# A change to a kernel

A Trainium2 kernel in raw Bass for eight cores. Each change is traced through the code before it is run; then its result is given, and at the end why.

## The inputs

From the reference program:

~~~python
kernel_name = 'mk_seq_preln_d1_jaxref_1024_b41d9e'
def setup_inputs(seed: int = 0):
    np.random.seed(seed)
    _w = jnp.asarray
    def _L0_attn_setup():
        import jax, jax.numpy as jnp
        import numpy as np
        BLOCK = 1024
        def _block_cumsum_flat(x):
            shape = x.shape
            flat = x.reshape(-1, BLOCK)
            y = jnp.cumsum(flat, axis=-1)
            return y.reshape(shape)
        key = jax.random.key(seed)
        k1, k2, k3 = jax.random.split(key, 3)
        b, s, h = (8, 4096, 1024)
        x = jax.random.normal(k1, (b, s, h), dtype=jnp.float32)
        bound = 1.0 / np.sqrt(h)
        W = jax.random.uniform(k2, (h, h), dtype=jnp.float32, minval=-bound, maxval=bound)
        bias = jax.random.uniform(k3, (h,), dtype=jnp.float32, minval=-bound, maxval=bound)
        return {'x': x, 'W': W, 'bias': bias}
    _L0_attn_in = _L0_attn_setup()
    def _L0_ffn_setup():
        import jax, jax.numpy as jnp
        import numpy as np
        D_IN, D_HID = (1024, 4096)
        def _ternary(key, shape):
            return jax.random.randint(key, shape, -1, 2).astype(jnp.float32)
        def _tlin(x, w, s):
            return jnp.einsum('bsi,oi->bso', x, w) * s
        key = jax.random.key(seed)
        ks = jax.random.split(key, 12)
        inv = lambda fan: 1.0 / np.sqrt(fan).astype(np.float32)
        return {'x': jax.random.normal(ks[0], (4, 2048, D_IN), dtype=jnp.float32), 'w1_w': _ternary(ks[1], (D_HID, D_IN)), 'w1_s': jax.random.uniform(ks[2], (D_HID,), dtype=jnp.float32) * inv(D_IN), 'w2_w': _ternary(ks[3], (D_HID, D_IN)), 'w2_s': jax.random.uniform(ks[4], (D_HID,), dtype=jnp.float32) * inv(D_IN), 'h1_w': _ternary(ks[5], (D_HID, D_HID)), 'h1_s': jax.random.uniform(ks[6], (D_HID,), dtype=jnp.float32) * inv(D_HID), 'h2_w': _ternary(ks[7], (D_HID, D_HID)), 'h2_s': jax.random.uniform(ks[8], (D_HID,), dtype=jnp.float32) * inv(D_HID), 'w3_w': _ternary(ks[9], (D_IN, D_HID)), 'w3_s': jax.random.uniform(ks[10], (D_IN,), dtype=jnp.float32) * inv(D_HID)}
    _L0_ffn_in = _L0_ffn_setup()
    _d = {
        "L0_attn_x": _L0_attn_in["x"],
        "L0_attn_W": _L0_attn_in["W"],
        "L0_attn_bias": _L0_attn_in["bias"],
        "L0_ffn_w1_w": _L0_ffn_in["w1_w"],
        "L0_ffn_w1_s": _L0_ffn_in["w1_s"],
        "L0_ffn_w2_w": _L0_ffn_in["w2_w"],
        "L0_ffn_w2_s": _L0_ffn_in["w2_s"],
        "L0_ffn_h1_w": _L0_ffn_in["h1_w"],
        "L0_ffn_h1_s": _L0_ffn_in["h1_s"],
        "L0_ffn_h2_w": _L0_ffn_in["h2_w"],
        "L0_ffn_h2_s": _L0_ffn_in["h2_s"],
        "L0_ffn_w3_w": _L0_ffn_in["w3_w"],
        "L0_ffn_w3_s": _L0_ffn_in["w3_s"],
    }
    _x0 = _d["L0_attn_x"]
    _d["L0_attn_x"] = jax.random.normal(jax.random.fold_in(jax.random.key(seed), 1), (8, 2048, 1024), dtype=_x0.dtype)
    del _x0
    return _d
~~~

## The kernel

This version passes the check below. Parts that the changes do not touch are left out, as marked.

~~~python
import numpy as np
import ml_dtypes
import concourse.bass as bass
import concourse.mybir as mybir
from contextlib import ExitStack
from concourse.bass_utils import run_bass_kernel_spmd
BF16NP = ml_dtypes.bfloat16
F32 = mybir.dt.float32
BF16 = mybir.dt.bfloat16
AF = mybir.ActivationFunctionType
ALU = mybir.AluOpType
ADD, SUB, MUL = ALU.add, ALU.subtract, ALU.mult
P = 128
C = 1024
HT = 512
NCH = 2
TPC = NCH * C
ND = 8
INV_D = 1.0 / 1024.0
# ... lines 20 to 31 left out
def opener(n, p):
    return (OPENS_FIRST if first(n) else OPENS)[p]
# ... lines 34 to 56 left out
for _c, _first in ((0, dict(B11=1, B21=8, B22=3, B12=2, T1=2, T3=0, T2=5, T4=6, X=4, XT=7)),
                   (1, dict(B11=1, B21=2, B22=3, B12=8, T1=8, T3=4, T2=7, T4=6, X=5, XT=0))):
    PLACES[_c, "h1"] = dict(_first, free=(_first["X"], _first["XT"]))
    for _l, _n in (("h1", "h2"), ("h2", "w3")):
# ... lines 61 to 68 stand in the diff
T_NO = {}
for _t in (1, 2, 3, 4):
    _n = 0
    for _c in range(NCH):
        for _l in range(3):
            for _k in ((8, 16) if _t == 4 else [p[1] for p in H1_PARTS[_c].values()] if _l == 0 else H23_PARTS[_t]):
                _n += 1
                T_NO[_t, _c, _l, _k] = _n
# ... lines 77 to 94 stand in the diff
        return nc.dram_tensor(name, shape, dt, kind="ExternalInput").ap()
    xT = din("xT", [1024, TPC])
    wT = din("wT", [1024, 1024])
# ... lines 98 to 106 left out
    biasr = din("biasr", [1, 1024])
    ones_d = din("ones", [P, P], BF16)
    outT = nc.dram_tensor("outT", [1024, TPC], F32, kind="ExternalOutput").ap()
    x1d = nc.dram_tensor("x1d", [1024, TPC], F32, kind="Internal").ap()
# ... lines 111 to 120 stand in the diff
            return ec(nc.semaphore(name))
        sl = [sb("sl%d" % i, 8192, BF16) for i in range(9)]
# ... lines 123 to 129 stand in the diff
        sh1_sb = sb("sh1_sb", 32, F32)
# ... lines 131 to 141 stand in the diff
        s_st12 = [sem("s_st12_%d" % i) for i in range(2)]
        s_st22 = [sem("s_st22_%d" % i) for i in range(2)]
        s_b12 = [sem("s_b12_%d" % i) for i in range(2)]
        s_b22 = [sem("s_b22_%d" % i) for i in range(2)]
# ... lines 146 to 154 stand in the diff
        v_uD = sem("v_uD")
# ... lines 156 to 165 stand in the diff
        def x_t(c, i):
            return f32(sl[2 * c + i // 4], 4096 * (i % 4), C)
        def w_raw(i):
            return f32(sl[4 + i // 4], 4096 * (i % 4), C)
        def w_cum(i):
            return sl[6][:, i * C:(i + 1) * C]
        def xbf(c, i):
            return sl[7 + c][:, i * C:(i + 1) * C]
# ... lines 174 to 195 stand in the diff
        def blk(q, b):
            return raw[q % 2][:, b * 2048:(b + 1) * 2048]
        def ssum(k):
            return sums[:, {1: 0, 2: 1, 4: 2}[k] * 2048: {1: 0, 2: 1, 4: 2}[k] * 2048 + 2048]
# ... lines 200 to 203 left out
        def x_blk(c, i, h, k0=0, k1=4):
            t = sl[PLACES[c, "h1"]["X"]]
# ... lines 206 to 233 left out
        def stage12(k):
            return tmp[:, 256 * (k % 2): 256 * (k % 2) + 256].bitcast(BF16)
        def stage22(k):
            return tmp[:, 512 + 256 * (k % 2): 512 + 256 * (k % 2) + 256].bitcast(BF16)
        q_h, s1_h, u2_h = tmp[:, 1024:1536], tmp[:, 3072:3584], tmp[:, 3584:4096]
        x11, x12, x21, x22 = (tmp[:, 512 * j: 512 * j + 512] for j in range(4))
        s1a, s1b, u2_o, q_o = (tmp[:, 2048 + 512 * j: 2560 + 512 * j] for j in range(4))
        def bank(key):
            return ps[CHAIN_AT[key] % 4]
        def bank_of(n, p):
            return bank(("P", n, opener(n, p)))
# ... lines 245 to 256 stand in the diff
            if p == 5:
                return v_c12, n + 1
# ... lines 259 to 280 stand in the diff
            def spill(n, k):
                c, i = divmod(n, NU)
                j = (i - 16) % 16
                m = hidden_upto(n)
                if j < 15:
                    e.wait_ge(a_c22, m)
                    e.dma_start(out=sp22[:, j * HT:(j + 1) * HT], in_=stage22(k)).then_inc(s_st22[k % 2], 16)
                    e.wait_ge(a_c12, m + 2 * pairs_upto(n))
                    e.dma_start(out=sp12[:, j * HT:(j + 1) * HT], in_=stage12(k)).then_inc(s_st12[k % 2], 16)
                    return
                nxt = NEXT[layer_of(i)]
                done = 15 * (m // 16)
                for t in range(2):
                    e.wait_ge(s_st12[t], 16 * ((done + 1 - t) // 2))
                e.wait_ge(s_pe, PE_AT["P", n, 1])
                for t, (k0, k1) in enumerate(SPILL_PARTS):
                    e.dma_start(out=opnd(c, nxt, "B12", k0, k1), in_=sp12[:, k0 * HT:k1 * HT]).then_inc(s_b12[t], 16)
                for t in range(2):
                    e.wait_ge(s_st22[t], 16 * ((done + 1 - t) // 2))
                e.wait_ge(s_pe, PE_AT["P", n, 6])
                for t, (k0, k1) in enumerate(SPILL_PARTS):
                    e.dma_start(out=opnd(c, nxt, "B22", k0, k1), in_=sp22[:, k0 * HT:k1 * HT]).then_inc(s_b22[t], 16)
            k = 0
            for c in range(NCH):
# ... lines 305 to 316 left out
                for j in range(4):
# ... lines 318 to 332 left out
                    if j == 0 and c == 0:
                        e.wait_ge(s_xnst, 16)
                        e.wait_ge(s_pe, PE_AT["P", NU - 5, 4])
                        e.dma_start(out=sl[PLACES[1, "h1"]["X"]][:, :], in_=xnd).then_inc(s_xnld, 16)
# ... lines 337 to 345 left out
        def _(e):
            def load(q, b):
                c, g = divmod(q, NQ)
                src, r = (w12, g) if g < 8 else (h1w, g - 8) if g < 24 else (h2w, g - 24) if g < 40 else (w3w, g - 40)
                r = 4 * r + b
                e.dma_start(out=blk(q, b), in_=src[r * P:(r + 1) * P, :]).then_inc(s_w[q % 2][b], 16)
            def refill(q):
                if q + 2 >= NCH * NQ:
# ... lines 354 to 356 left out
                load(q + 2, 2)
                load(q + 2, 0)
                e.wait_ge(s_pe, PE_AT["P", n, 3])
# ... lines 360 to 377 stand in the diff
                    if n == 0:
                        e.wait_ge(s_x1[0], 128)
                        e.wait_ge(s_x1[1], 128)
                    e.wait_ge(v_c22, doubled(n))
                    e.wait_ge(a_c12, hidden_upto(n) + 2 * pairs_upto(n))
                    for h, name in enumerate(("B12", "B22")):
                        e.tensor_tensor(opnd(c, "h1", name, p), half(gate1, h), half(c22_big, h), MUL).then_inc(g_u1, 1)
                    e.wait_ge(v_c21, doubled(n))
                    for h, name in enumerate(("B11", "B21")):
                        e.tensor_tensor(opnd(c, "h1", name, p), half(gate0, h), half(c21_big, h), MUL).then_inc(g_u0, 1)
# ... lines 388 to 391 left out
        @block.tensor
        def _(e):
# ... lines 394 to 424 stand in the diff
                m.then_inc(s_pe, 1)
            def weights_ready(n, p):
# ... lines 427 to 431 left out
            def chain_ready(n, p):
                if p == opener(n, p):
# ... lines 434 to 446 left out
            def first_layer(c, pr):
                n = NU * c + pr
                q = group_of(n)
                for p in ORDER:
                    weights_ready(n, p)
                    chain_ready(n, p)
                    if pr == 0 and p in (1, 2, 3):
                        if c == 0:
                            e.wait_ge(v_xn, ND)
# ... lines 456 to 465 left out
            def operand_ready(n, p, k):
# ... lines 467 to 471 left out
                elif l == 0:
                    if k in (0, 15):
                        if p in (1, 2, 3):
                            e.wait_ge(g_u1 if p == 3 else g_u0, 2 * (16 * c + max(k + 1, 15)))
# ... lines 476 to 495 left out
            def unit(n):
                c, i = divmod(n, NU)
                q = group_of(n)
                for p in order_of(n):
                    weights_ready(n, p)
                    chain_ready(n, p)
                    for k in range(16):
                        if first(n):
                            operand_ready(n, p, k)
                        opens = p == opener(n, p) or (first(n) and p in SECOND_BANK)
                        m = e.matmul(one_bank(n, p), lhs(q, p)[:, k * P:(k + 1) * P],
# ... lines 507 to 566 stand in the diff
                if k == 1:
                    if q:
# ... lines 569 to 572 left out
                elif k == 2:
# ... lines 574 to 577 left out
                    e.tensor_tensor(ssum(2), ssum(1), blk(q, 0), SUB).then_inc(v_S[2], 1)
                elif k == 3:
                    e.wait_ge(v_S[1], q + 1)
                    e.wait_ge(w[0], 16 * (q // 2 + 1))
                    e.tensor_tensor(blk(q, 2), blk(q, 0), blk(q, 2), SUB).then_inc(v_S[3], 1)
                else:
# ... lines 584 to 587 left out
                    e.tensor_tensor(ssum(4), blk(q, 1), ssum(2), SUB).then_inc(v_S[4], 1)
            def x_sums(c):
                if c == 0:
                    e.wait_ge(v_xn, 8)
                else:
                    e.wait_ge(s_xnld, 16)
                e.tensor_tensor(x_sum3(c, 3), x_blk(c, 1, 1), x_blk(c, 0, 1), SUB).then_inc(v_X[3], 1)
                e.wait_ge(v_X[3], c + 1)
                e.tensor_tensor(x_sum3(c, 2), x_sum3(c, 3), x_blk(c, 0, 0), ADD).then_inc(v_X[2], 1)
                e.tensor_tensor(x_blk(c, 0, 1), x_blk(c, 0, 1), x_blk(c, 0, 0), SUB).then_inc(v_X[1], 1)
                e.wait_ge(v_X[2], c + 1)
                e.tensor_tensor(x_sum3(c, 4), x_blk(c, 1, 0), x_sum3(c, 2), SUB).then_inc(v_X[4], 1)
            def t3(c, layer, k0, k1):
                e.tensor_tensor(opnd(c, layer, "T3", k0, k1), opnd(c, layer, "B22", k0, k1),
                                opnd(c, layer, "B12", k0, k1), SUB).then_inc(v_T[3], 1)
# ... lines 603 to 606 left out
            def t1(c, layer, k0, k1):
                e.tensor_tensor(opnd(c, layer, "T1", k0, k1), opnd(c, layer, "B12", k0, k1),
                                opnd(c, layer, "B11", k0, k1), SUB).then_inc(v_T[1], 1)
            def t4(c, l):
                layer = ("h1", "h2", "w3")[l]
                for k0, k1 in ((0, 8), (8, 16)):
                    e.tensor_tensor(opnd(c, layer, "T4", k0, k1), opnd(c, layer, "B21", k0, k1),
                                    opnd(c, layer, "T2", k0, k1), SUB).then_inc(v_T[4], 1)
            def scale2(pr, h):
                return s2_sb[:, 2 * pr + h: 2 * pr + h + 1]
            def first_layer(c, pr):
# ... lines 618 to 628 left out
                for h in range(2):
                    e.scalar_tensor_tensor(half(q_big(c), h), half(D, h), scale2(pr, h), half(s1s_big(c), h),
                                           MUL, ADD).then_inc(v_q, 1)
# ... lines 632 to 638 left out
                if n:
                    e.wait_ge(g_u1, 2 * pairs_upto(n - 1))
# ... lines 641 to 643 left out
                for h in range(2):
                    e.scalar_tensor_tensor(half(c22_big, h), half(B, h), scale2(pr, h), half(q_big(c), h),
                                           MUL, ADD).then_inc(v_c22, 1)
# ... lines 647 to 650 left out
                if n:
                    e.wait_ge(g_u0, 2 * pairs_upto(n - 1))
                for h in range(2):
                    e.scalar_tensor_tensor(half(c21_big, h), half(B, h), scale2(pr, h), half(s1s_big(c), h),
                                           MUL, ADD).then_inc(v_c21, 1)
                if pr == 15:
                    weight_sum(group_of(n) + 1, 4)
                    weight_sum(group_of(n) + 1, 3)
                if pr in H1_PARTS[c]:
                    hidden_sums(c, *H1_PARTS[c][pr])
                if pr == 15:
                    hidden_sums(c, *H1_PARTS[c][16])
            def hidden_sums(c, k0, k1):
                e.wait_ge(g_u1, 2 * (16 * c + k1))
# ... lines 665 to 671 stand in the diff
            def hidden(n):
                c, i = divmod(n, NU)
# ... lines 674 to 750 left out
            def outputs(n):
# ... lines 752 to 782 left out
                e.scalar_tensor_tensor(x22, B, sb_, x22, MUL, ADD).then_inc(v_c22, 1)
                e.wait_ge(s_pe, PE_AT["P", n, 3])
                e.wait_ge(v_r12, outs_upto(n))
                e.scalar_tensor_tensor(x12, D, sa, x12, MUL, ADD).then_inc(v_c12, 1)
                e.wait_ge(s_pe, PE_AT["P", n, 4])
                e.wait_ge(v_r21, outs_upto(n))
                e.scalar_tensor_tensor(x21, B, sb_, x21, MUL, ADD).then_inc(v_c21, 1)
                if c == 0 and j == 1:
                    x_sums(1)
            def outputs_first(n):
# ... lines 793 to 800 left out
                e.scalar_tensor_tensor(u2_o, B, sa, s1a, MUL, ADD).then_inc(v_u2, 1)
                e.wait_ge(s_rx[1], w)
                e.scalar_tensor_tensor(x12, D, sa, x12, MUL, ADD).then_inc(v_uD, 1)
# ... lines 804 to 807 left out
                e.scalar_tensor_tensor(x11, A, sa, x11, MUL, ADD).then_inc(e_c11, 1)
# ... lines 809 to 813 left out
                e.scalar_tensor_tensor(x12, D2, sa, x12, MUL, ADD).then_inc(v_c12, 1)
                e.wait_ge(s_rx[3], w)
                e.scalar_tensor_tensor(x22, D2, sb_, x22, MUL, ADD).then_inc(v_r22, 1)
                e.wait_ge(s_pe, PE_AT["P", n, 7])
                e.scalar_tensor_tensor(q_o, B, sb_, s1b, MUL, ADD).then_inc(v_q, 1)
# ... lines 819 to 823 left out
                weight_sum(q + 1, 1)
                weight_sum(q + 1, 2)
# ... lines 826 to 834 stand in the diff
            e.tensor_tensor_scan(bsum, ones_row[0:1, :], brow, 0.0, MUL, ADD).then_inc(v_bsum, 1)
            for i in range(ND):
# ... lines 837 to 886 stand in the diff
                    if i in (16, 32):
                        hidden_first(n)
# ... lines 889 to 893 left out
                        outputs(n)
        @block.scalar
# ... lines 896 to 917 stand in the diff
                e.wait_ge(s_pe, PE_AT["P", n, 1])
                if n:
                    e.wait_ge(v_u2, n)
                    e.wait_ge(v_c21, doubled(n - 1))
                e.activation(s1_big(c), A[:, :], AF.Copy).then_inc(a_s1, 1)
                for h in range(2):
                    e.activation(half(s1s_big(c), h), half(A, h), AF.Copy,
                                 scale=s2_sb[:, 2 * pr + h: 2 * pr + h + 1]).then_inc(a_s1s, 1)
# ... lines 926 to 933 stand in the diff
                e.wait_ge(v_c12, n + 1)
                if n:
                    e.wait_ge(g_u1, 2 * pairs_upto(n - 1))
                for h in range(2):
                    e.activation(half(gate1, h), half(u2_big(c), h), AF.Silu,
                                 scale=s1_sb[:, 2 * pr + h: 2 * pr + h + 1]).then_inc(a_c12, 1)
            def hidden(n, k):
# ... lines 941 to 945 left out
                lo, hi = sh[:, j:j + 1], sh[:, 16 + j:17 + j]
# ... lines 947 to 949 left out
                e.activation(s1_h, A, AF.Copy).then_inc(a_s1, 1)
                e.wait_ge(s_pe, PE_AT["P", n, 2])
                e.activation(opnd(c, nxt, "B11", j), A, AF.Gelu, scale=lo).then_inc(e_c11, 1)
                e.wait_ge(v_c22, doubled(n))
                if i == 16:
                    e.wait_ge(g_u0, 32 * (c + 1))
                if j < 15 and k >= 2:
                    e.wait_ge(s_st22[k % 2], 16 * (k // 2))
                e.activation(stage22(k) if j < 15 else opnd(c, nxt, "B22", 15), q_h, AF.Gelu, scale=hi).then_inc(a_c22, 1)
# ... lines 959 to 961 left out
                e.activation(stage12(k) if j < 15 else opnd(c, nxt, "B12", 15), u2_h, AF.Gelu, scale=lo).then_inc(a_c12, 1)
                e.wait_ge(v_c21, doubled(n))
                e.activation(opnd(c, nxt, "B21", j), s1_h, AF.Gelu, scale=hi).then_inc(a_c21, 1)
            def outputs(n):
                j = n % NU - 48
                A = one_bank(n, 1)
                e.wait_ge(s_pe, PE_AT["P", n, 1])
                e.wait_ge(v_c21, doubled(n - 1))
# ... lines 970 to 1005 stand in the diff
                for i in range(48, NU):
                    outputs(NU * c + i)
    return nc
_NC_CACHE = None
def kernel(L0_attn_x, L0_attn_W, L0_attn_bias,
# ... lines 1011 to 1028 left out
    shared = dict(wT=wT, w12=w12, h1w=h1w, h2w=h2w, w3w=w3w,
                  s1c=col(L0_ffn_w1_s, 32), s2c=col(L0_ffn_w2_s, 32),
                  sh1c=col(L0_ffn_h1_s, 32), sh2c=col(L0_ffn_h2_s, 32), s3c=col(L0_ffn_w3_s, 8),
                  biasr=asc(np.asarray(L0_attn_bias, np.float32).reshape(1, 1024)),
# ... lines 1033 to 1045 left out
~~~

## The check

Each version is built for the chip and then run in the instruction-level simulator with its race detector on. The run must end, and the outputs must be finite and agree with the reference within bounds. A version can fail by a data race, a semaphore race, a deadlock, NaN or inf, wrong values, a read of memory that it has not written, or a refusal by the build. The simulator fills memory that was never written with NaN and refuses most reads of bytes that still belong to an earlier tile. The race detector takes semaphore waits and drains, with what follows from them, as order. Queue order serves between TensorE's matmuls and transposes, except in the row-tile case below; on another engine it does not order a compute instruction's write after an earlier compute instruction's read, whatever the distance. It also counts as data races, when nothing orders them, two engines on one PSUM bank and 32-partition quadrant, reads included; two matmuls from different row tiles of one tiling mode into one bank and quadrant; and two Pool instructions in which different Q7 cores both read or both write the same 16 partitions, the cores being counted from each operand's start partition. A wait on an engine's compute instruction covers its earlier compute instructions. Most reads of SBUF or PSUM bytes last written under another tensor's name are refused, padding included.

## Change 1, to the kernel above

~~~diff
--- before.py
+++ after.py
@@ -61,8 +61,8 @@
         _o = PLACES[_c, _l]
         PLACES[_c, _n] = dict(B11=_o["free"][0], B21=_o["free"][1], B12=_o["B11"], T1=_o["B11"], B22=_o["T2"],
                               T3=_o["T1"], T2=_o["B21"], T4=_o["T3"], free=(_o["B22"], _o["T4"]))
-H1_PARTS = ({7: (0, 2), 8: (2, 4), 9: (4, 6), 10: (6, 8), 11: (8, 10), 12: (10, 12), 13: (12, 13), 14: (13, 14),
-             15: (14, 15), 16: (15, 16)},
+H1_PARTS = ({8: (0, 2), 9: (2, 4), 10: (4, 6), 11: (6, 8), 12: (8, 10), 13: (10, 12), 14: (12, 13), 15: (13, 15),
+             16: (15, 16)},
             {pr: (pr - 1, pr) for pr in range(1, 17)})
 SPILL_PARTS = ((0, 8), (8, 15))
 H23_PARTS = {3: (8, 15, 16), 2: (8, 16), 1: (16,)}
@@ -77,18 +77,22 @@
 NEXT = {"w12": "h1", "h1": "h2", "h2": "w3"}
 RHS = {1: "B11", 2: "B21", 3: "B22", 4: "T4", 5: "T1", 6: "T2", 7: "T3"}
 def tensor_order():
-    def sums(k, c):
-        return [("S", k, c), ("SS", k, c)]
-    out = sums(1, 0) + [("H", 0, o) for o in range(6)] + sums(1, 1) + [("H", 0, 6), ("H", 0, 7)]
-    out += [("H", 1, o) for o in range(4)] + sums(2, 0) + [("H", 1, o) for o in range(4, 8)]
+    def norm(k, c):
+        return [("LN", k, c, 0), ("LN", k, c, 1)]
+    out = [("BIAS",), ("LN", 1, 0, 0), ("H0", 0), ("H0", 1), ("LN", 1, 0, 1), ("H0", 2)] + [("H", 0, o) for o in range(6)]
+    out += norm(1, 1) + [("H", 0, 6), ("H", 0, 7), ("H", 1, 0), ("H", 1, 1)] + norm(2, 0)
+    out += [("H", 1, o) for o in range(2, 8)]
     for n in range(NCH * NU):
         out += [("P", n, p) for p in order_of(n)]
-        if n == 0:
-            out += sums(2, 1)
+        if n == 1:
+            out += norm(2, 1)
     return out
 PE_AT = {k: i + 1 for i, k in enumerate(tensor_order())}
-CHAINS = [k for k in tensor_order() if k[0] != "P" or opener(k[1], k[2]) == k[2]]
+CHAINS = [k for k in tensor_order() if k[0] not in ("P", "H") or (k[0] == "H" and k[1:] not in ((0, 0), (0, 1), (0, 2)))
+          or (k[0] == "P" and opener(k[1], k[2]) == k[2])]
 CHAIN_AT = {k: i for i, k in enumerate(CHAINS)}
+for _o in range(3):
+    CHAIN_AT["H", 0, _o] = CHAIN_AT["H0", _o]
 def build_nc():
     nc = bass.Bass("TRN2", target_bir_lowering=False)
     def din(name, shape, dt=F32):
@@ -111,10 +115,8 @@
     xnd = nc.dram_tensor("xnd", [P, 8192], BF16, kind="Internal").ap()
     sp12 = nc.dram_tensor("sp12", [P, 8192], BF16, kind="Internal").ap()
     sp22 = nc.dram_tensor("sp22", [P, 8192], BF16, kind="Internal").ap()
-    bcum = nc.dram_tensor("bcum", [1, 1024], F32, kind="Internal").ap()
     with ExitStack() as stack:
         ec = stack.enter_context
-        ec(nc.allow_non_contiguous_dma(reason="the bias as columns, 4 KB once"))
         def sb(name, n, dt):
             return ec(nc.sbuf_tensor(name, [P, n], dt))
         def sem(name):
@@ -123,7 +125,6 @@
         raw = [sb("raw%d" % i, 8192, BF16) for i in range(2)]
         sums = sb("sums", 3 * 2048, BF16)
         tmp = sb("tmp", 4096, F32)
-        mean = sb("mean", HT, F32)
         ones_sb = sb("ones_sb", P, BF16)
         s1_sb = sb("s1_sb", 32, F32)
         s2_sb = sb("s2_sb", 32, F32)
@@ -131,11 +132,12 @@
         sh2_sb = sb("sh2_sb", 32, F32)
         s3_sb = sb("s3_sb", 8, F32)
         bias_sb = sb("bias_sb", 8, F32)
-        cst = sb("cst", 2, F32)
+        cst = sb("cst", 3, F32)
         ps = [ec(nc.psum_tensor("ps%d" % i, [P, C], F32)) for i in range(4)]
-        s_const, s_brow, s_bout, s_bias = sem("s_const"), sem("s_brow"), sem("s_bout"), sem("s_bias")
+        s_const, s_brow = sem("s_const"), sem("s_brow")
         s_wl = [sem("s_wl%d" % i) for i in range(ND)]
-        s_xl = [[sem("s_xl%d_%d" % (c, i)) for i in range(ND)] for c in range(NCH)]
+        s_x0l = [[sem("s_x0l%d_%d" % (h, i)) for i in range(ND)] for h in range(2)]
+        s_x1l = [sem("s_x1l%d" % i) for i in range(ND)]
         s_x1 = [sem("s_x1_%d" % c) for c in range(NCH)]
         s_xnst, s_xnld = sem("s_xnst"), sem("s_xnld")
         s_w = [[sem("s_w%d_%d" % (i, b)) for b in range(4)] for i in range(2)]
@@ -146,9 +148,9 @@
         s_rx = [sem("s_rx%d" % i) for i in range(4)]
         s_out = [sem("s_out%d" % i) for i in range(4)]
         s_pe = sem("s_pe")
-        v_set, v_bsum, v_wcum = sem("v_set"), sem("v_bsum"), sem("v_wcum")
-        v_xbf, v_mean, v_msq, v_sum, v_var = sem("v_xbf"), sem("v_mean"), sem("v_msq"), sem("v_sum"), sem("v_var")
-        v_xc, v_t, v_xb2, v_rbf, v_xn = sem("v_xc"), sem("v_t"), sem("v_xb2"), sem("v_rbf"), sem("v_xn")
+        v_set, v_bsum, v_wcum, v_bias = sem("v_set"), sem("v_bsum"), sem("v_wcum"), sem("v_bias")
+        v_xbf, v_var, v_xc, v_xn = sem("v_xbf"), sem("v_var"), sem("v_xc"), sem("v_xn")
+        v_t, v_x1 = sem("v_t"), sem("v_x1")
         v_S = {k: sem("v_S%d" % k) for k in (1, 2, 3, 4)}
         v_T = {k: sem("v_T%d" % k) for k in (1, 2, 3, 4)}
         v_X = {k: sem("v_X%d" % k) for k in (1, 2, 3, 4)}
@@ -156,10 +158,11 @@
         v_u2, v_q, v_c22, v_c12, v_c21 = sem("v_u2"), sem("v_q"), sem("v_c22"), sem("v_c12"), sem("v_c21")
         v_r12, v_r21, v_r22 = sem("v_r12"), sem("v_r21"), sem("v_r22")
         e_c11 = sem("e_c11")
-        a_sq, a_ln, a_exp, a_xb = sem("a_sq"), sem("a_ln"), sem("a_exp"), sem("a_xb")
+        a_sq, a_cast, a_mbf, a_msq = sem("a_sq"), sem("a_cast"), sem("a_mbf"), sem("a_msq")
+        a_ln, a_exp = sem("a_ln"), sem("a_exp")
         a_s1, a_s1s = sem("a_s1"), sem("a_s1s")
         a_c22, a_c12, a_c21 = sem("a_c22"), sem("a_c12"), sem("a_c21")
-        g_x1, g_u0, g_u1 = sem("g_x1"), sem("g_u0"), sem("g_u1")
+        g_u0, g_u1 = sem("g_u0"), sem("g_u1")
         block = ec(nc.Block())
         def f32(t, lo, n):
             return t[:, lo // 2: lo // 2 + 2 * n].bitcast(F32)
@@ -174,22 +177,21 @@
         def xb2(c, i):
             return sl[4 + c][:, i * C:(i + 1) * C]
         def sq(k, c, i):
-            t = sl[0] if (k, c) == (2, 1) else raw[1]
+            t = {(1, 0): raw[1], (1, 1): raw[0], (2, 0): raw[1], (2, 1): sl[0]}[k, c]
             return t[:, i * C:(i + 1) * C]
         def half(ap, h):
             return ap[:, h * HT:(h + 1) * HT]
-        def r1(c):
-            return tmp[:, c * C:(c + 1) * C]
-        def t_tmp(c, o):
-            if o % 2 == 0:
-                return tmp[:, 2048:3072]
-            return f32(sl[5], 0, C) if c == 0 else f32(sl[7], 12288, C)
-        msq = tmp[:, 3072:3584]
-        mbf = tmp[:, 3584:4096].bitcast(BF16)
-        r2 = (f32(sl[7], 0, HT), f32(sl[7], 12288, HT))
-        rbf = (sl[7][:, 1024:2048], sl[7][:, 7168:8192])
-        def var2(c, h):
-            return r2[c] if h == 0 else msq
+        def msq(k, c, h):
+            return f32(sl[8], 8192 + 2048 * h, HT) if (k, c) == (2, 1) else tmp[:, 2048 + 512 * h: 2560 + 512 * h]
+        def var(k, c, h):
+            if (k, c) == (2, 1):
+                return f32(sl[8], 12288 + 2048 * h, HT)
+            lo = C * (k == 1 and c == 1) + HT * h
+            return tmp[:, lo:lo + HT]
+        def root1(c):
+            return tmp[:, C * c: C * c + C]
+        mbf = tmp[:, 3072:3584].bitcast(BF16)
+        rbf = (tmp[:, 3584:4096].bitcast(BF16), sl[7][:, 7168:8192])
         ones_row = sums[:, 0:C]
         brow = sums[0:1, 2048:4096].bitcast(F32)
         bsum = sums[0:1, 4096:6144].bitcast(F32)
@@ -245,12 +247,14 @@
         def one_bank(n, p):
             return half(bank_of(n, p), 1 if first(n) and p in SECOND_BANK else 0)
         def read_out(key):
-            if key[0] == "S":
-                return v_mean, ln_no(key[1], key[2], 1)
-            if key[0] == "SS":
-                return v_var, ln_no(key[1], key[2], 1)
+            if key[0] == "BIAS":
+                return v_bias, 1
+            if key[0] == "LN":
+                return v_var, ln_no(*key[1:])
+            if key[0] == "H0":
+                return v_x1, key[1] + 1
             if key[0] == "H":
-                return v_t, 8 * key[1] + key[2] + 1
+                return v_x1, 8 * key[1] + key[2] + 1
             n, p = key[1], key[2]
             if p == 1:
                 return e_c11, doubled(n)
@@ -259,22 +263,28 @@
             if p == 3:
                 return v_c22, doubled(n)
             return v_c21, doubled(n)
+        def xbf_no(c, h, i):
+            return 16 + i + 1 if c else 8 * h + i + 1
+        def sq_no(k, c, h, i):
+            return 8 * h + i + 1 if (k, c) == (1, 0) else 8 + 8 * (2 * (k - 1) + c) + i + 1
+        def xc_no(k, c, h, i):
+            return 8 * h + i + 1 if (k, c) == (1, 0) else 8 + 8 * (2 * (k - 1) + c) + i + 1
         def ln_no(k, c, h):
             return 2 * {(1, 0): 0, (1, 1): 1, (2, 0): 2, (2, 1): 3}[k, c] + h + 1
         @block.sync
         def _(e):
+            e.dma_start(out=brow, in_=biasr).then_inc(s_brow, 16)
             for i in range(ND):
                 e.dma_start(out=w_raw(i), in_=wT[i * P:(i + 1) * P, :]).then_inc(s_wl[i], 16)
+            for h in range(2):
+                for i in range(ND):
+                    e.dma_start(out=half(x_t(0, i), h), in_=xT[i * P:(i + 1) * P, h * HT:(h + 1) * HT]
+                                ).then_inc(s_x0l[h][i], 16)
+            for i in range(ND):
+                e.dma_start(out=x_t(1, i), in_=xT[i * P:(i + 1) * P, C:2 * C]).then_inc(s_x1l[i], 16)
             for c in range(NCH):
                 for i in range(ND):
-                    e.dma_start(out=x_t(c, i), in_=xT[i * P:(i + 1) * P, c * C:(c + 1) * C]).then_inc(s_xl[c][i], 16)
-            e.wait_ge(v_bsum, 1)
-            e.dma_start(out=bcum, in_=bsum).then_inc(s_bout, 16)
-            e.wait_ge(s_bout, 16)
-            e.dma_start(out=bias_sb[:, :], in_=bcum.rearrange("a (t p) -> p (a t)", p=P)).then_inc(s_bias, 16)
-            for c in range(NCH):
-                for i in range(ND):
-                    e.wait_ge(g_x1, ND * c + i + 1)
+                    e.wait_ge(v_x1, ND * c + i + 1)
                     e.dma_start(out=x1d[i * P:(i + 1) * P, c * C:(c + 1) * C], in_=x_t(c, i)).then_inc(s_x1[c], 16)
             e.wait_ge(v_xn, 16)
             e.dma_start(out=xnd, in_=sl[5][:, :]).then_inc(s_xnst, 16)
@@ -360,18 +370,12 @@
                 load(q + 2, 1)
                 e.wait_ge(s_pe, PE_AT["P", n, 4])
                 load(q + 2, 3)
-            e.wait_ge(s_xl[0][ND - 1], 16)
+            e.wait_ge(s_pe, PE_AT["LN", 1, 1, 1])
             for b in (2, 3, 0, 1):
                 load(0, b)
-            for c in range(NCH):
-                for o in range(ND):
-                    e.wait_ge(v_t, ND * c + o + 1)
-                    e.wait_ge(a_xb, ND * c + o + 1)
-                    e.tensor_tensor(x_t(c, o), x_t(c, o), t_tmp(c, o), ADD).then_inc(g_x1, 1)
-                    if c == 1 and o == 4:
-                        e.wait_ge(s_pe, PE_AT["SS", 2, 0])
-                        for b in (2, 3, 0, 1):
-                            load(1, b)
+            e.wait_ge(s_pe, PE_AT["LN", 2, 0, 1])
+            for b in (2, 3, 0, 1):
+                load(1, b)
             for c in range(NCH):
                 for p in range(16):
                     n = NU * c + p
@@ -394,31 +398,40 @@
             def wait_banks(key):
                 if CHAIN_AT[key] >= 4:
                     e.wait_ge(*read_out(CHAINS[CHAIN_AT[key] - 4]))
-            def stats(k, c):
-                wait_banks(("S", k, c))
-                if (k, c) == (1, 0):
+            def bias_columns():
+                e.wait_ge(v_bsum, 1)
+                for t in range(ND):
+                    m = e.matmul(bank(("BIAS",))[:, t:t + 1], bsum[:, t * P:(t + 1) * P], cst[0:1, 2:3], start=True, stop=True)
+                m.then_inc(s_pe, 1)
+            def norm(k, c, h):
+                key = ("LN", k, c, h)
+                wait_banks(key)
+                if (k, c, h) == (1, 0, 0):
                     e.wait_ge(s_const, 96)
                 for i in range(ND):
+                    if k == 1:
+                        e.wait_ge(v_xbf, xbf_no(c, h, i))
+                    else:
+                        e.wait_ge(a_cast, ND * c + i + 1)
                     src = xbf(c, i) if k == 1 else xb2(c, i)
-                    e.wait_ge(v_xbf if k == 1 else v_xb2, ND * c + i + 1)
-                    for h in range(2):
-                        m = e.matmul(half(bank(("S", k, c)), h), ones_sb[:, :], half(src, h),
-                                     start=(i == 0), stop=(i == ND - 1))
+                    e.matmul(half(bank(key), 0), ones_sb[:, :], half(src, h), start=(i == 0), stop=(i == ND - 1))
+                    e.wait_ge(a_sq, sq_no(k, c, h, i))
+                    m = e.matmul(half(bank(key), 1), ones_sb[:, :], half(sq(k, c, i), h), start=(i == 0), stop=(i == ND - 1))
                 m.then_inc(s_pe, 1)
-                wait_banks(("SS", k, c))
+            def attn_half(c, o, h):
+                if c == 0 and o == 0 and h == 0:
+                    e.wait_ge(v_wcum, ND)
                 for i in range(ND):
-                    e.wait_ge(a_sq, ND * (2 * (k - 1) + c) + i + 1)
-                    for h in range(2):
-                        m = e.matmul(half(bank(("SS", k, c)), h), ones_sb[:, :], half(sq(k, c, i), h),
-                                     start=(i == 0), stop=(i == ND - 1))
+                    if o == 0:
+                        e.wait_ge(v_xc, xc_no(1, c, h, i))
+                    m = e.matmul(half(bank(("H", c, o)), h), w_cum(i)[:, o * P:(o + 1) * P], half(xbf(c, i), h),
+                                 start=(i == 0), stop=(i == ND - 1))
                 m.then_inc(s_pe, 1)
             def attn(c, o):
                 wait_banks(("H", c, o))
-                if c == 0 and o == 0:
-                    e.wait_ge(v_wcum, ND)
                 for i in range(ND):
                     if o == 0:
-                        e.wait_ge(v_xc, ND * c + i + 1)
+                        e.wait_ge(v_xc, xc_no(1, c, 1, i))
                     for h in range(2):
                         m = e.matmul(half(bank(("H", c, o)), h), w_cum(i)[:, o * P:(o + 1) * P], half(xbf(c, i), h),
                                      start=(i == 0), stop=(i == ND - 1))
@@ -507,60 +520,68 @@
                                      opnd(c, layer_of(i), RHS[p], k),
                                      start=(opens and k == 0), stop=(k == 15), skip_group_check=True)
                     m.then_inc(s_pe, 1)
-            stats(1, 0)
-            for o in range(6):
+            bias_columns()
+            norm(1, 0, 0)
+            for o in range(3):
+                if o == 2:
+                    norm(1, 0, 1)
+                wait_banks(("H0", o))
+                attn_half(0, o, 0)
+            for o in range(3):
+                attn_half(0, o, 1)
+            for o in range(3, 6):
                 attn(0, o)
-            stats(1, 1)
+            norm(1, 1, 0)
+            norm(1, 1, 1)
             attn(0, 6)
             attn(0, 7)
-            for o in range(4):
-                attn(1, o)
-            stats(2, 0)
-            for o in range(4, 8):
+            attn(1, 0)
+            attn(1, 1)
+            norm(2, 0, 0)
+            norm(2, 0, 1)
+            for o in range(2, 8):
                 attn(1, o)
             for c in range(NCH):
                 for pr in range(16):
                     first_layer(c, pr)
-                    if c == 0 and pr == 0:
-                        stats(2, 1)
+                    if c == 0 and pr == 1:
+                        norm(2, 1, 0)
+                        norm(2, 1, 1)
                 for i in range(16, NU):
                     unit(NU * c + i)
         @block.vector
         def _(e):
-            def mean_of(k, c):
-                for h in range(2):
-                    j = ln_no(k, c, h)
-                    e.wait_ge(s_pe, PE_AT["S", k, c])
-                    e.tensor_scalar_mul(mean[:, :], half(bank(("S", k, c)), h), INV_D).then_inc(v_mean, 1)
-                    e.wait_ge(v_mean, j)
-                    e.tensor_copy(half(mbf, h), mean[:, :]).then_inc(v_sum, 1)
-                    e.tensor_tensor(msq, mean[:, :], mean[:, :], MUL).then_inc(v_msq, 1)
-                    e.wait_ge(v_msq, j)
-                    e.wait_ge(s_pe, PE_AT["SS", k, c])
-                    e.scalar_tensor_tensor(half(r1(c), h) if k == 1 else var2(c, h), half(bank(("SS", k, c)), h),
-                                           INV_D, msq, MUL, SUB).then_inc(v_var, 1)
-                e.wait_ge(v_sum, ln_no(k, c, 1))
+            def variance(k, c, h):
+                e.wait_ge(a_msq, ln_no(k, c, h))
+                e.scalar_tensor_tensor(var(k, c, h), half(bank(("LN", k, c, h)), 1), INV_D, msq(k, c, h), MUL, SUB
+                                       ).then_inc(v_var, 1)
+            def cast(c, i, h):
+                e.wait_ge(s_x0l[h][i] if c == 0 else s_x1l[i], 16)
+                if c == 0:
+                    e.tensor_copy(half(xbf(0, i), h), half(x_t(0, i), h)).then_inc(v_xbf, 1)
+                else:
+                    e.tensor_copy(xbf(1, i), x_t(1, i)).then_inc(v_xbf, 1)
+            def center_half(i, h):
+                e.wait_ge(a_mbf, ln_no(1, 0, h))
+                e.tensor_sub(half(xbf(0, i), h), half(xbf(0, i), h), half(mbf, h)).then_inc(v_xc, 1)
             def center(k, c, i):
                 t = xbf(c, i) if k == 1 else xb2(c, i)
+                e.wait_ge(a_mbf, ln_no(k, c, 1))
                 e.tensor_sub(t, t, mbf).then_inc(v_xc, 1)
             def scaled(c, i):
-                e.wait_ge(v_xc, 16 + 8 * c + i + 1)
+                e.wait_ge(a_exp, ln_no(2, c, 1))
+                e.wait_ge(v_xc, xc_no(2, c, 1, i))
                 e.tensor_mul(xb2(c, i), xb2(c, i), rbf[c]).then_inc(v_xn, 1)
-            def root(c):
-                for h in range(2):
-                    e.wait_ge(a_exp, ln_no(2, c, h))
-                    e.tensor_copy(half(rbf[c], h), var2(c, h)).then_inc(v_rbf, 1)
-                e.wait_ge(v_rbf, 2 * c + 2)
-            def weighted(c, o):
+            def residual(c, o):
+                h = bank(("H", c, o))
                 e.wait_ge(s_pe, PE_AT["H", c, o])
-                if o < 2:
+                if o == 0:
                     e.wait_ge(a_exp, ln_no(1, c, 1))
-                if ND * c + o >= 2:
-                    e.wait_ge(g_x1, ND * c + o - 1)
-                e.tensor_tensor(t_tmp(c, o), bank(("H", c, o))[:, :], r1(c), MUL).then_inc(v_t, 1)
-            def cast2(c, o):
-                e.wait_ge(g_x1, ND * c + o + 1)
-                e.tensor_copy(xb2(c, o), x_t(c, o)).then_inc(v_xb2, 1)
+                    e.wait_ge(a_sq, sq_no(1, c, 1, ND - 1))
+                    e.wait_ge(v_xbf, xbf_no(c, 1, ND - 1))
+                e.tensor_tensor(h[:, :], h[:, :], root1(c), MUL).then_inc(v_t, 1)
+                e.wait_ge(v_t, ND * c + o + 1)
+                e.scalar_tensor_tensor(x_t(c, o), h[:, :], bias_sb[:, o:o + 1], x_t(c, o), ADD, ADD).then_inc(v_x1, 1)
             def weight_sum(q, k):
                 w = s_w[q % 2]
                 n = last_unit(q - 1) if q else None
@@ -665,7 +686,7 @@
                 e.wait_ge(g_u0, 2 * (16 * c + k1))
                 if k0 == 0 and c == 0:
                     e.wait_ge(s_xnst, 16)
-                    e.wait_ge(s_pe, PE_AT["SS", 2, 1])
+                    e.wait_ge(s_pe, PE_AT["LN", 2, 1, 1])
                 t3(c, "h1", k0, k1)
                 t2(c, "h1", k0, k1, T_NO[3, c, 0, k1])
                 t1(c, "h1", k0, k1)
@@ -826,9 +847,9 @@
                 e.wait_ge(s_pe, PE_AT["P", n, 4])
                 e.wait_ge(v_r21, outs_upto(n))
                 e.scalar_tensor_tensor(x21, B2, sb_, x21, MUL, ADD).then_inc(v_c21, 1)
-            e.wait_ge(s_const, 96)
             e.memset(cst[:, 0:1], EPS)
             e.memset(cst[:, 1:2], -0.5)
+            e.memset(cst[:, 2:3], 1.0)
             e.memset(ones_row, 1.0).then_inc(v_set, 1)
             e.wait_ge(v_set, 1)
             e.wait_ge(s_brow, 16)
@@ -837,50 +858,63 @@
                 e.wait_ge(s_wl[i], 16)
                 e.tensor_tensor_scan(w_cum(i), ones_row, w_raw(i), 0.0, MUL, ADD).then_inc(v_wcum, 1)
             for i in range(ND):
-                e.wait_ge(s_xl[0][i], 16)
-                e.tensor_copy(xbf(0, i), x_t(0, i)).then_inc(v_xbf, 1)
-            mean_of(1, 0)
+                cast(0, i, 0)
+            e.wait_ge(s_pe, PE_AT["BIAS",])
+            e.tensor_copy(bias_sb[:, :], bank(("BIAS",))[:, 0:ND]).then_inc(v_bias, 1)
+            for i in range(2):
+                cast(0, i, 1)
             for i in range(ND):
-                center(1, 0, i)
+                center_half(i, 0)
+            variance(1, 0, 0)
+            for i in range(2, ND):
+                cast(0, i, 1)
+            for i in range(3):
+                cast(1, i, 0)
             for i in range(ND):
-                e.wait_ge(s_xl[1][i], 16)
-                e.tensor_copy(xbf(1, i), x_t(1, i)).then_inc(v_xbf, 1)
+                center_half(i, 1)
+            variance(1, 0, 1)
+            for i in range(3, ND):
+                cast(1, i, 0)
+            e.wait_ge(v_bias, 1)
+            for o in range(6):
+                residual(0, o)
+            for i in range(ND):
+                center(1, 1, i)
+            for h in range(2):
+                variance(1, 1, h)
+            residual(0, 6)
+            residual(0, 7)
+            residual(1, 0)
+            residual(1, 1)
             e.wait_ge(v_wcum, ND)
-            for o in range(ND):
-                weighted(0, o)
-                if o >= 1:
-                    cast2(0, o - 1)
-                if o == 5:
-                    mean_of(1, 1)
-                if o >= 6:
-                    for i in range(4 * (o - 6), 4 * (o - 5)):
-                        center(1, 1, i)
-            cast2(0, 7)
-            e.wait_ge(s_bout, 16)
             for k in (1, 2):
                 weight_sum(0, k)
-            for o in range(ND):
-                weighted(1, o)
-                if o >= 1:
-                    cast2(1, o - 1)
-                if o == 3:
-                    mean_of(2, 0)
-                    root(0)
-                if o >= 4:
-                    for i in range(2 * (o - 4), 2 * (o - 3)):
-                        center(2, 0, i)
-                        scaled(0, i)
+            e.wait_ge(v_x1, ND)
+            for h in range(2):
+                variance(2, 0, h)
+            for i in range(ND):
+                center(2, 0, i)
+            done = 0
+            for o in (2, 3, 4):
+                residual(1, o)
+                for i in range(done, (2, 5, 8)[o - 2]):
+                    scaled(0, i)
+                done = (2, 5, 8)[o - 2]
+            residual(1, 5)
             x_sums(0)
-            cast2(1, 7)
+            residual(1, 6)
+            residual(1, 7)
+            e.wait_ge(s_const, 96)
             for c in range(NCH):
                 for pr in range(16):
                     first_layer(c, pr)
-                    if c == 0 and pr == 0:
-                        mean_of(2, 1)
-                        root(1)
-                    if c == 0 and 1 <= pr <= 4:
-                        for i in range(2 * (pr - 1), 2 * pr):
+                    if c == 0 and pr == 1:
+                        for h in range(2):
+                            variance(2, 1, h)
+                    if c == 0 and 3 <= pr <= 6:
+                        for i in range(2 * (pr - 3), 2 * (pr - 2)):
                             center(2, 1, i)
+                        for i in range(2 * (pr - 3), 2 * (pr - 2)):
                             scaled(1, i)
                 for i in range(16, NU):
                     n = NU * c + i
@@ -896,22 +930,29 @@
         def _(e):
             for dst, src in ((ones_sb, ones_d), (s1_sb, s1c), (s2_sb, s2c), (sh1_sb, sh1c), (sh2_sb, sh2c), (s3_sb, s3c)):
                 e.dma_start(out=dst[:, :], in_=src).then_inc(s_const, 16)
-            e.dma_start(out=brow, in_=biasr).then_inc(s_brow, 16)
-            e.wait_ge(s_const, 96)
             e.wait_ge(v_set, 1)
+            def square_half(i, h):
+                e.wait_ge(s_x0l[h][i], 16)
+                e.activation(half(sq(1, 0, i), h), half(x_t(0, i), h), AF.Square).then_inc(a_sq, 1)
             def square(k, c, i):
                 e.activation(sq(k, c, i), x_t(c, i), AF.Square).then_inc(a_sq, 1)
-            def roots(k, c):
-                for h in range(2):
-                    r = half(r1(c), h) if k == 1 else var2(c, h)
-                    e.wait_ge(v_var, ln_no(k, c, h))
-                    e.activation(r, r, AF.Ln, bias=cst[:, 0:1]).then_inc(a_ln, 1)
-                    e.wait_ge(a_ln, ln_no(k, c, h))
-                    e.activation(r, r, AF.Exp, scale=cst[:, 1:2]).then_inc(a_exp, 1)
-            def biased(c, i):
-                e.wait_ge(v_xbf, ND * c + i + 1)
-                e.wait_ge(a_sq, ND * c + i + 1)
-                e.activation(x_t(c, i), x_t(c, i), AF.Identity, bias=bias_sb[:, i:i + 1]).then_inc(a_xb, 1)
+            def cast2(c, o):
+                e.wait_ge(v_x1, ND * c + o + 1)
+                e.activation(xb2(c, o), x_t(c, o), AF.Copy).then_inc(a_cast, 1)
+                square(2, c, o)
+            def mean_of(k, c, h):
+                S = half(bank(("LN", k, c, h)), 0)
+                e.wait_ge(s_pe, PE_AT["LN", k, c, h])
+                if (k, c) != (1, 0):
+                    e.wait_ge(v_xc, xc_no(k, c, 0, 0) - 1)
+                e.activation(half(mbf, h), S, AF.Copy, scale=INV_D).then_inc(a_mbf, 1)
+                e.activation(msq(k, c, h), S, AF.Square, scale=INV_D).then_inc(a_msq, 1)
+            def root(k, c, h):
+                v = var(k, c, h)
+                e.wait_ge(v_var, ln_no(k, c, h))
+                e.activation(v, v, AF.Ln, bias=cst[:, 0:1]).then_inc(a_ln, 1)
+                e.wait_ge(a_ln, ln_no(k, c, h))
+                e.activation(v if k == 1 else half(rbf[c], h), v, AF.Exp, scale=cst[:, 1:2]).then_inc(a_exp, 1)
             def first_layer(c, pr):
                 n = NU * c + pr
                 A = bank_of(n, 1)
@@ -926,8 +967,6 @@
                 e.wait_ge(s_pe, PE_AT["P", n, 2])
                 if n:
                     e.wait_ge(g_u0, 2 * pairs_upto(n - 1))
-                else:
-                    e.wait_ge(g_x1, 16)
                 for h in range(2):
                     e.activation(half(gate0, h), half(A, h), AF.Silu,
                                  scale=s1_sb[:, 2 * pr + h: 2 * pr + h + 1]).then_inc(e_c11, 1)
@@ -970,36 +1009,49 @@
                 e.activation(s1a, A, AF.Copy, scale=s3_sb[:, j:j + 1]).then_inc(a_s1s, 1)
                 e.activation(s1b, A, AF.Copy, scale=s3_sb[:, 4 + j:5 + j]).then_inc(a_s1s, 1)
             for i in range(ND):
-                e.wait_ge(s_xl[0][i], 16)
-                square(1, 0, i)
-            roots(1, 0)
-            e.wait_ge(s_bias, 16)
+                square_half(i, 0)
+            mean_of(1, 0, 0)
             for i in range(ND):
-                biased(0, i)
-            e.wait_ge(s_pe, PE_AT["SS", 1, 0])
-            for i in range(ND):
-                e.wait_ge(s_xl[1][i], 16)
+                square_half(i, 1)
+            root(1, 0, 0)
+            for i in range(2):
+                e.wait_ge(s_x1l[i], 16)
                 square(1, 1, i)
-            for i in range(ND):
-                biased(1, i)
-            roots(1, 1)
-            e.wait_ge(s_pe, PE_AT["SS", 1, 1])
-            for o in range(ND):
-                e.wait_ge(g_x1, o + 1)
-                square(2, 0, o)
+            mean_of(1, 0, 1)
+            root(1, 0, 1)
+            for i in range(2, ND):
+                e.wait_ge(s_x1l[i], 16)
+                square(1, 1, i)
+            e.wait_ge(s_pe, PE_AT["LN", 1, 0, 1])
+            for o in range(4):
+                cast2(0, o)
+            for h in range(2):
+                mean_of(1, 1, h)
+            for h in range(2):
+                root(1, 1, h)
+            for o in range(4, ND):
+                cast2(0, o)
+            for h in range(2):
+                mean_of(2, 0, h)
+            for h in range(2):
+                root(2, 0, h)
             e.wait_ge(s_x1[0], 128)
-            e.wait_ge(a_sq, 3 * ND)
-            for o in range(ND):
-                if o == 4:
-                    roots(2, 0)
-                e.wait_ge(g_x1, ND + o + 1)
-                square(2, 1, o)
+            for o in range(5):
+                cast2(1, o)
+            e.wait_ge(s_const, 96)
             k = 0
             for c in range(NCH):
                 for pr in range(16):
                     first_layer(c, pr)
                     if c == 0 and pr == 0:
-                        roots(2, 1)
+                        for o in range(5, ND):
+                            cast2(1, o)
+                    if c == 0 and pr == 1:
+                        for h in range(2):
+                            mean_of(2, 1, h)
+                    if c == 0 and pr == 2:
+                        for h in range(2):
+                            root(2, 1, h)
                 for i in range(16, 48):
                     hidden(NU * c + i, k)
                     k += i % 16 < 15
~~~

### Trace

1. Hunks in order.
- `H1_PARTS[0]` starts one pair later; parts are now 8..16, with (13,15) at pair 15.
- `tensor_order`: S/SS chains become LN chains per half (sums in half 0, squares in half 1), plus BIAS and H0. `CHAINS` and `CHAIN_AT` follow.
- `bcum`, `mean` and the non-contiguous permission go; `cst` grows to 3 columns.
- Semaphores: `s_x0l`, `s_x1l`, `v_bias`, `v_x1`, `a_cast`, `a_mbf`, `a_msq` are added; `g_x1`, `a_xb` and others go.
- `sq`, `msq`, `var`, `root1`, `mbf`, `rbf` are re-placed in `tmp`, `raw`, `sl[0]`, `sl[7]`, `sl[8]`.
- Sync issues `brow` and the x halves; Pool loads wait on LN; the Pool residual add goes.
- PE gets `bias_columns`, `norm`, `attn_half`.
- Vector gets `variance`, `cast`, `residual`; Scalar gets `mean_of`, `cast2`, `root`.

2. PSUM rotation. CHAINS: BIAS 0, LN100 1, H0_0 2, H0_1 3, LN101 4, H0_2 5, H3 6, H4 7, H5 8, LN110 9, LN111 10, H6 11, H7 12, H(1,0) 13, H(1,1) 14, LN200 15, LN201 16, H(1,2) 17 up to H(1,7) 22, then P. LN101 takes bank 0 and waits `v_bias` 1. H0_2 takes bank 1 and waits LN100's `v_var` 1. H3 takes bank 2 and waits `v_x1` 1; H4 bank 3, `v_x1` 2; H5 bank 0, `v_var` 2; LN110 bank 1, `v_x1` 3. LN111 bank 2, `v_x1` 4. H6 bank 3, `v_x1` 5; H7 bank 0, `v_x1` 6; H(1,0) bank 1, `v_var` 3; H(1,1) bank 2, `v_var` 4; LN200 bank 3, `v_x1` 7; LN201 bank 0, `v_x1` 8; H(1,2) bank 1, `v_x1` 9. The variance increment also needs `a_msq`, so Scalar's two reads of the sums half are finished by then. Rotation closes.

3. Does one bank meet two engines? A [P,1024] F32 tensor is two 2 KiB banks, so the halves are separate. In `mean_of` Scalar reads half 0 and Vector reads half 1 after `a_msq`; `mean_of` waits `PE_AT["LN",...]`. `attn_half(0,o,1)` writes half 1 of H0 banks, and residual waits for `PE_AT["H",0,o]`, the later marker. PE order: BIAS, LN100, H0_0, H0_1, LN101, H0_2, then H(0,0..2), H3..H5, as issued. The counts agree.

4. Could PE and Vector lock? H0_2 needs `v_var` 1 (Vector `variance(1,0,0)`, before LN101 results). That needs `a_msq` 1, which Scalar gives after `square_half(i,0)`. `attn_half(0,0,0)` needs `v_xc` 1..8, from `center_half(i,0)`, issued after two casts. LN101 needs `v_xbf` 16 (`variance(1,0,0)` stands before the remaining casts and needs LN100 only) and `a_sq` 16. Scalar issues `square_half(.,1)` after `mean_of(1,0,0)`. This closes.
H0 half 1 needs `v_xc` 16 from `center_half(i,1)`, which needs `a_mbf` 2: Scalar `mean_of(1,0,1)` after `root(1,0,0)`, itself on `v_var` 1. Vector `residual(0,0)` needs `a_exp` for `ln_no(1,0,1)`=2, from `root(1,0,1)` on `v_var` 2. It also needs `a_sq` 16. Closes.

5. Cast c=1. `xbf_no(1,h,i)`=17+i; cast `cast(1,i,0)` covers whole rows. LN110 on PE: `a_sq` `sq_no(1,1,h,i)` = 8+8+i+1 = 17+i, matching squares after 16 halves. The squares target `raw[0]`, loaded by Pool only after `PE_AT["LN",1,1,1]`. `sq(2,0)` reuses `raw[1]`, and Scalar waits `PE_AT["LN",1,0,1]` before `cast2`. Pool's load of `raw[1]` waits `PE_AT["LN",2,0,1]`. `sl[0]` for (2,1): `x_t(0,i)` for i<4, read by the x1d DMA, so Scalar waits `s_x1[0]` 128. `x_t(0)` readers on Scalar are its own and earlier, with no write overtaking: the wait on `s_x1` follows `v_x1`, but `cast2(0,o)`'s reads of `sl[0]` precede Scalar's own write by queue only. The rule on the check says queue order on another engine does not order a write after an earlier read. Is there a wait that covers them? `mean_of(2,0,0)` waits `s_pe` LN(2,0,0), and PE waited `a_cast` 8 and `a_sq` `sq_no(2,0,0,7)`=32. So the reads are covered.

6. `sl[4+c]` for `xb2`: xb2(0) lies in `sl[4]`, raw W rows 0..3. Readers are the scans on Vector, `v_wcum`. `cast2(0,0)` waits `v_x1` 1; the Vector's residual is after the scans, and a wait on Vector's later instruction covers earlier ones. `xb2(1)` in `sl[5]` is likewise. Closes.

7. `tmp` regions. var(1,0) and `root1(0)` hold 0..1024; var(1,1) and `root1(1)` 1024..2048; msq 2048..3072; mbf 3072..3584; rbf[0] 3584..4096; var(2,0) 0..1024.
- `msq(k,c,h)` rewritten by Scalar for (1,1) after (1,0): the Vector read by `variance(1,0,h)` must be finished. Scalar waited `v_var` 1 and 2 through `root(1,0,*)`. For (2,0): `root(1,1,*)` waited `v_var` 3 and 4. Closes.
- `var(2,0)` written by Vector over `root1(0)`, read by residual(0,o): Vector waits `v_x1` 8 first. Closes.
- `mbf` rewritten: `mean_of` waits `v_xc` `xc_no(k,c,0,0)-1`: for (1,1), 16; for (2,0), `xc_no`=8+16+1-1=24; for (2,1), 8+24=32. Each covers the prior centers. For (1,0,1) the other half of mbf is written. Closes.

8. Deadlock around (1,1). Vector issues residual(0,0..5), then `center(1,1,i)` needing `a_mbf` 4. Scalar runs `cast2(0,0..3)` on `v_x1` 1..4, then `mean_of(1,1)`, on LN111, which PE issues after H5 and `v_x1` 4. Then `variance(1,1,h)`, then Scalar `root`. Residual(1,0) needs `a_exp` 4. Then `cast2(0,4..7)` needs `v_x1` 8. LN200 needs `a_cast` 8, `a_sq` 32, and comes after H(1,1), which needs `v_var` 4 and `v_xc` 24. Vector residual(1,0), (1,1) before variance(2,0). Scalar `mean_of(2,0)` after `cast2(0,7)`. Closes.

9. Later half. `scaled(0,i)` waits `a_exp` 6; `root(2,0)` needs `v_var` 6, given earlier. `cast2(1,0..4)` precede Scalar's first layer; casts 5..7 follow pair 0. Norm (2,1) comes after PE pair 1. Vector pair 1 needs Scalar pair 1, which stands after casts 5..7 on `v_x1` 16; then `mean_of(2,1)` waits LN210. LN210 needs banks freed by pair-1 or pair-0 chains, all read before variance(2,1). Scalar reaches `mean_of` after its pair 1. `root(2,1)` comes after pair 2; Vector's center at pr 3. Closes.

10. `tmp` handover: Scalar `first_layer` at n=0 lost its wait on `g_x1` 16. gate and s1 buffers lie in lines left out, at least some in `tmp`. Vector's `scaled(0)` reads of rbf[0], and var(2,0) by Scalar, end before residual(1,5)+; PE's pair 0 waits `v_xn` 8, and Scalar waits `s_pe` of that pair. `root1(1)` is read by residual(1,7). P1 of n=0 is chain 23, waiting H(1,3)'s `v_x1` 12; chain 26, the fourth P opener, waits `v_x1` 15. Scalar's first write, s1_big, may then precede residual(1,7)'s read of `root1(1)`. However `cast2(1,0..4)` only proves `v_x1` 13. Does s1_big(0) or gate0 touch `tmp` 1024..2048 floats? Those definitions are left out. PE P1 needs `v_xn` and, presumably, `v_X` sums; x_sums stand between residual(1,5) and residual(1,6), so nothing printed orders Scalar past residual(1,7). The removed wait used to cover Pool, and formerly t_tmp's r1 read for c=1 ended through `v_t` before `g_x1`; s1_big was already written before that wait, so s1_big was not relying on it. gate0 was written after it.

11. sl[7], sl[8]: rbf[1] in `sl[7]` upper part (x bf 0, row 7) and msq/var(2,1) in `sl[8]` 8192..., beyond column 8191? `f32(sl[8], 8192+2048h, HT)` takes byte offsets: column 4096 on, rows 4..7 of xbf(1), read by PE H(1,7). Scalar writes it after LN210 on PE, later in order. PLACES for c=0: XT=7, X=4, T4=6, T2=5, T3=0, B12=2, B21=8. B21 of h1 in `sl[8]` receives Pool tiles p from pair 0: tile p covers columns p*512, so 4096 is tile 8. msq and var(2,1) use tiles 8..15. Root (2,1) reads var after pair 2; Pool writes tile 8 at pair 8, after `v_c21` of pair 8, which follows `scaled(1)` waits on `a_exp`. Closes. T2=5 is in `sl[5]`, xb2(1): part (0,2) now at pair 8 waits `s_xnst` 16, after `scaled(1,7)` at pair 6. T3=0 over sq(2,1): PE LN211 is waited.

12. rbf[1] in `sl[7]` columns 7168..8191; XT is x_sum3 in `sl[7]`. x_sum3 layout is left out; three sums of 2048 fill 6144, below 7168, and the passing code used the same columns for rbf[1].

13. Constants and bias. `ones_sb` waits `s_const` 96 on PE; `cst` memsets precede `ones_row`'s counted one, and `v_bsum` follows. `cst[0:1,2:3]` is [1,1] fp32, lhsT [1,128], output [128,1]: bias o = t column, legal. brow DMA lies in `sums`, disjoint from ones_row. weight_sum(0,1) overwrites ones_row after `v_wcum` 8; bsum's PE read ends before `v_bias`. `bias_sb` is awaited.

14. T_NO takes H1_PARTS values in insertion order: `hidden_sums` at pair 15 does (13,15), then 16's (15,16). Operand waits for `g_u` at k=15 and max(k+1,15) match.

15. The riskiest access is Scalar's gate0 write in the first pair without the `g_x1` wait; what places it is unseen, while `PE_AT["P",0,2]` and `v_x1` rotation order most of it. No printed line fails, so a pass is forecast, with a data race on `tmp` next.

Verdict before the run: it passes the check (chance of passing: 66 in 100).

### Result

The version passed the check. It also gave the right result on a Trainium2 chip.

## Why change 1 passed

A near version deadlocked:

~~~text
DeadlockException: Deadlock detected!
simulate(): machine quiescent with 5 timeline(s) still parked — deadlock:
  Core 0: DVE waits for PE, PE waits for DVE.
  Core 0: DVE is stuck at I-13705 (EventSemaphore, just before kernel.py:651): s_pe (Sem162) is 44 and must be >= 45. PE I-2133 (Matmult, kernel.py:476) would add 1, but comes 8 instructions after I-2125, where PE is stuck; 711 more instructions would add to it.
  Core 0: PE is stuck at I-2125 (EventSemaphore, just before kernel.py:476): v_var (Sem168) is 6 and must be >= 7. DVE I-13726 (TensorScalarPtr, kernel.py:556) would add 1, but comes 21 instructions after I-13705, where DVE is stuck; 1 more instruction would add to it.
[cut]
~~~

From that version to this one:

~~~diff
--- before.py
+++ after.py
@@ -909,5 +909,5 @@
                 for pr in range(16):
                     first_layer(c, pr)
-                    if c == 0 and pr == 2:
+                    if c == 0 and pr == 1:
                         for h in range(2):
                             variance(2, 1, h)
~~~

The tightest place is the bank handover around `norm(2, 1, …)`. `tensor_order` puts both LN chains after `n == 1`. Counted from it, BIAS to `H(1,7)` make 26 `s_pe` increments, pairs 0 and 1 make 14, and the two LN chains make 41 and 42, so pair 2's third product makes 45. `wait_banks` makes a chain wait for the reader of the chain four places earlier. For `("LN", 2, 1, 0)` that reader is `v_var` at `ln_no` 7.

The message shows this. PE stands at `s_pe` 44, two products into pair 2, waiting for `v_var` 7. In the near version `if c == 0 and pr == 2:` puts `variance(2, 1, h)` behind `first_layer(0, 2)`, where DVE waits for `s_pe` 45. The increment it owes PE comes 21 instructions later, and the one further adder is the second half.

Here `if c == 0 and pr == 1:` issues both variances before Vector enters pair 2. Their `a_msq` comes from Scalar's `mean_of(2, 1, h)`, also at `pr == 1`, which waits for the LN markers and for `v_xc` 32, the last `center(2, 0, i)`, which Vector issues before pair 0.

The deciding rule is the code's rotation over the four `ps` tensors, each of two PSUM banks, with in-order issue on each engine. The body of `chain_ready` is left out; the message confirms its wait.

The trace in hindsight. The forecast was right. Step 9 decided it, but only in part: it followed what `LN210` needs and Vector's place for `variance(2,1)`. It never asked which chain of pair 2 waits for `v_var` 7, the wait that deadlocked the near version.

Step 10 is false at "chain 23, waiting H(1,3)'s `v_x1` 12": index 19 is `H(1,4)`, so 13. It is false again at "chain 26, the fourth P opener, waits `v_x1` 15": index 22 is `H(1,7)`, so 16.

Step 10 on s1_big and gate0, and step 12 on the x_sum3 layout, rested on left-out lines. The pass settles both doubts for the checker, and the chip run gave the right result.

To carry over. When reductions that share rotating PSUM banks are moved between pairs of work, find the later chain that reuses each bank and check that its reader is issued on its engine before that engine waits for the later chain's pair.
